# A change to a kernel

A Trainium2 kernel in Tile. Each change is traced through the code before it is run; then its result is given, and at the end why.

## The inputs

From the reference program:

~~~python
kernel_name = 'mk_decoder_postln_d4_seqx_r8_d5ea24'
~~~

The reference program's inputs, by name, type and shape:

~~~text
x: float32 [32, 64, 128]
ctx_1024: float32 [32, 64, 128]
mask_1x1xSxS2_bk0: bool [1, 1, 64, 64]
mask_Bx1x1xS2_ik0: int32 [32, 1, 1, 64]
mask_1x1xSxS2_ik0: int32 [1, 1, 64, 64]
L0_attn_wq: float32 [128, 128]
L0_attn_bq: float32 [128]
L0_attn_wk: float32 [128, 128]
L0_attn_bk: float32 [128]
L0_attn_wv: float32 [128, 128]
L0_attn_bv: float32 [128]
L0_attn_wo: float32 [128, 128]
L0_attn_bo: float32 [128]
L0_xattn_Wq_c: float32 [128, 128]
L0_xattn_bq_c: float32 [128]
L0_xattn_Wk_s: float32 [128, 128]
L0_xattn_bk_s: float32 [128]
L0_xattn_Wv_s: float32 [128, 128]
L0_xattn_bv_s: float32 [128]
L0_xattn_Wq_s: float32 [128, 128]
L0_xattn_bq_s: float32 [128]
L0_xattn_Wk_c: float32 [128, 128]
L0_xattn_bk_c: float32 [128]
L0_xattn_Wv_c: float32 [128, 128]
L0_xattn_bv_c: float32 [128]
L0_xattn_Wg: float32 [128, 256]
L0_xattn_bg: float32 [128]
L0_ffn_wqkv: float32 [2, 128, 1536]
L0_ffn_q_scale: float32 [2, 64]
L0_ffn_k_scale: float32 [2, 64]
L0_ffn_wo: float32 [2, 512, 128]
L0_ffn_ln_g: float32 [2, 128]
L0_ffn_ln_b: float32 [2, 128]
L0_ffn_w1: float32 [2, 128, 682]
L0_ffn_b1: float32 [2, 682]
L0_ffn_w2: float32 [2, 341, 128]
L0_ffn_b2: float32 [2, 128]
L1_attn_wq: float32 [1024, 128]
L1_attn_w_kv_down: float32 [64, 128]
L1_attn_w_k_up: float32 [1024, 64]
L1_attn_w_v_up: float32 [1024, 64]
L1_attn_wo: float32 [128, 1024]
L1_xattn_Wq: float32 [128, 128]
L1_xattn_Wk: float32 [128, 128]
L1_xattn_Wv: float32 [128, 128]
L1_xattn_Wo: float32 [128, 128]
L1_xattn_bo: float32 [128]
L1_ffn_Wr: float32 [8, 128]
L1_ffn_br: float32 [8]
L1_ffn_W1: float32 [8, 512, 128]
L1_ffn_b1: float32 [8, 512]
L1_ffn_W2: float32 [8, 128, 512]
L1_ffn_b2: float32 [8, 128]
L2_attn_Wq: float32 [128, 128]
L2_attn_bq: float32 [128]
L2_attn_Wk: float32 [128, 128]
L2_attn_bk: float32 [128]
L2_attn_Wv: float32 [128, 128]
L2_attn_bv: float32 [128]
L2_attn_Wo: float32 [128, 128]
L2_attn_bo: float32 [128]
L2_xattn_Wq: float32 [128, 128]
L2_xattn_bq: float32 [128]
L2_xattn_Wk: float32 [128, 128]
L2_xattn_bk: float32 [128]
L2_xattn_Wv: float32 [128, 128]
L2_xattn_bv: float32 [128]
L2_xattn_Wo: float32 [128, 128]
L2_xattn_bo: float32 [128]
L2_ffn_gate_w: float32 [128, 8]
L2_ffn_gate_b: float32 [8]
L2_ffn_w1: float32 [8, 128, 512]
L2_ffn_b1: float32 [8, 512]
L2_ffn_w2: float32 [8, 512, 128]
L2_ffn_b2: float32 [8, 128]
L3_attn_Wq: float32 [128, 128]
L3_attn_bq: float32 [128]
L3_attn_Wk: float32 [128, 128]
L3_attn_bk: float32 [128]
L3_attn_Wv: float32 [128, 128]
L3_attn_bv: float32 [128]
L3_attn_Wo: float32 [128, 128]
L3_attn_bo: float32 [128]
L3_attn_token_positions: int32 [256]
L3_xattn_Wq: float32 [128, 128]
L3_xattn_bq: float32 [128]
L3_xattn_Wk: float32 [128, 128]
L3_xattn_bk: float32 [128]
L3_xattn_Wv: float32 [128, 128]
L3_xattn_bv: float32 [128]
L3_ffn_kernel: bfloat16 [128, 128]
L3_ffn_input_scale: float32 [1]
L3_ffn_kernel_scale: float32 [1]
L3_ffn_bias: bfloat16 [128]
~~~

## The kernel

This version passes the check below. Parts that the changes do not touch are left out, as marked.

~~~python
import math
from contextlib import ExitStack
import ml_dtypes
import numpy as np
import concourse.bass as bass
import concourse.tile as tile
from concourse import mybir
from concourse._compat import with_exitstack
F32 = mybir.dt.float32
BF16 = mybir.dt.bfloat16
I32 = mybir.dt.int32
U8 = mybir.dt.uint8
U32 = mybir.dt.uint32
AF = mybir.ActivationFunctionType
ALU = mybir.AluOpType
AX = mybir.AxisListType
P = 128
B, S, D = 32, 64, 128
NT = B * S
NBLK = 4
TB = NT // NBLK
BPB = B // NBLK
TPB = TB // P
# ... lines 24 to 32 stand in the diff
MASKED = -float(2.0**66)
EPS = 1e-5
def _constants():
# ... lines 36 to 39 left out
    c["ident2"] = (p[:, None] % 64 == p[None, :] % 64).astype(f)
    q, k = p % 64, np.arange(64)
    c["causal"] = np.where(k[None, :] <= q[:, None], f(0), f(MASKED)).astype(f)
    c["head4"] = ((p[:, None] % 32) // 8 == np.arange(4)[None, :]).astype(f)
# ... lines 44 to 52 stand in the diff
        (f(2.0) * np.arange(4, dtype=f) / f(8) * f(math.log(10000.0))).astype(f)
    )
    th3 = pos[:, None] * (f(1.0) / f(10000.0) ** (np.arange(0, 8, 2, dtype=f) / f(8)))
    for name, th in (("r0", th0), ("r3", th3)):
        th = th.astype(f)[:, (p % 8) // 2].T
        cos, sin = np.cos(th), np.sin(th) * sgn8
        s8 = f(1.0 / math.sqrt(8))
# ... lines 60 to 68 left out
    half = np.arange(0, 64, 2, dtype=f)
    base = (half + f(0.4 * 64)) / f(1.4 * 64)
# ... lines 71 to 90 left out
        self.rows, self.n, self.at, self.pieces = rows, 0, {}, []
# ... lines 92 to 94 left out
        self.at[name] = (self.n, a.shape[1], a.shape[0])
# ... lines 96 to 102 left out
def _packs(i):
# ... lines 104 to 106 left out
    def pack(name, **pieces):
        packs[name] = pk = _Pack(P)
        for n, a in pieces.items():
# ... lines 110 to 116 stand in the diff
    def attn8(name, pre, names, rope=False, bias=True, out=True):
        wq, wk, wv, wo = (np.asarray(i[pre + n]) for n in names[:3] + (names[3] if out else names[2],))
        pc = dict(wq=wq.T, wk=wk.T, wv=wv.T)
# ... lines 120 to 166 left out
    row = lambda v: np.asarray(v).reshape(1, -1)
# ... lines 168 to 183 left out
    at = {n: pk.at for n, pk in packs.items()}
# ... lines 185 to 210 left out
def bc(ap, axis, n):
    ap = ap.unsqueeze(axis)
    shape = list(ap.shape)
    shape[axis] = n
    return ap.to_broadcast(shape)
# ... lines 216 to 218 left out
    def at(self, step, place, f):
        self.work.setdefault((step, place), []).append(f)
# ... lines 221 to 224 left out
class Decoder:
    def __init__(self, ctx, tc, ins, at, out):
        self.tc, self.nc, self.ins, self.at, self.out = tc, tc.nc, ins, at, out
        pool = lambda name, **k: ctx.enter_context(tc.tile_pool(name=name, bufs=1, **k))
        self.keep, self.work = pool("keep"), None
# ... lines 230 to 236 stand in the diff
        n = 1024 if tag == "S" else 512
        return self.psum.tile([P, n], F32, tag=tag, name=name, bufs=self.BUFS8[tag])
    def sb(self, shape, tag, bufs, dt=F32):
        return self.work.tile(shape, dt, tag=tag, name=tag, bufs=bufs)
    def q2(self, shape, name, dt=F32):
        return self.work.tile(shape, dt, tag="q2", name=name, bufs=self.NQ[0])
    def q4(self, shape, name, dt=F32):
        return self.work.tile(shape, dt, tag="q4", name=name, bufs=self.NQ[1])
    def const(self, shape, name, dt=F32, bufs=1):
        return self.keep.tile(shape, dt, tag=name, name=name, bufs=bufs)
    def once(self, shape, name, dt=F32):
        return self.sb(shape, name, 1, dt)
    def load(self, tile_, src):
        self.nc.sync.dma_start(tile_, src)
    ROTATING = dict(
# ... lines 252 to 254 left out
    def load_pack(self, name):
        n = self.ins[name].shape[1]
        tag, bufs = self.ROTATING.get(name, ("w_" + name, 1))
        t = self.keep.tile([P, n], F32, tag=tag, name="w_" + name, bufs=bufs)
        src = self.ins[name]
        if src.shape[0] == 1:
            src = src[0].partition_broadcast(P)
        self.load(t[:, :n], src)
        return {k: t[:r if r > 1 else P, o : o + w] for k, (o, w, r) in self.at[name].items()}
    def mm(self, out, lhsT, rhs, start=True, stop=True):
        self.nc.tensor.matmul(out, lhsT=lhsT, rhs=rhs, start=start, stop=stop)
    def tt(self, out, a, b, op, eng=None):
        (eng or self.nc.vector).tensor_tensor(out=out, in0=a, in1=b, op=op)
# ... lines 268 to 280 stand in the diff
            if b == 0:
                self.rows = self.load_pack("rows")
# ... lines 283 to 292 left out
        self.alibi = self.const([P, 2048], "alibi", BF16)
# ... lines 294 to 297 left out
        self.ident = self.c["ident"]
        self.ident2 = self.const([P, P], "ident2", BF16)
        nc.vector.tensor_copy(self.ident2, self.c["ident2"])
        self.identb = self.const([P, P], "identb", BF16)
        nc.vector.tensor_copy(self.identb, self.c["ident"])
        self.causal = self.const([P, 64], "causal", BF16)
# ... lines 304 to 315 stand in the diff
        for n in range(2):
            v = self.const([P, BPB, 8, 2, 9], f"v8_{n}")
            nc.gpsimd.memset(v, 0.0)
# ... lines 319 to 334 stand in the diff
        nc.gpsimd.tensor_scalar(r[:, :n], var, EPS, None, ALU.add)
        self.tt(r[:, :n], r[:, :n], self.nhalf[:, :n], ALU.pow, nc.gpsimd)
        return r
    def layernorm(self, z, last=False):
        nc = self.nc
        st = self.sb([P, TPB, 6], "bnst", 3)
# ... lines 341 to 353 left out
    def transposed(self, x):
        ps = self.ps("M", "xTps")
        for t in range(TPB):
            self.nc.tensor.transpose(ps[:, t * P : (t + 1) * P], x[:, t, :], self.ident)
        xT = self.const([P, TB], "xT", bufs=6)
        self.nc.scalar.copy(xT, ps)
        return xT
    def residual(self, x, row):
# ... lines 362 to 368 stand in the diff
        for t in range(TPB):
# ... lines 370 to 376 stand in the diff
                eng.tensor_scalar(
                    x[:, t, :], z[:, t, :], mv[:, t, 0:1], r[:, t : t + 1], ALU.subtract, ALU.mult
                )
        else:
            nb = self.sb([P, TPB], "nb", 3)
# ... lines 382 to 388 stand in the diff
            self.nc.tensor.transpose(ps[:, t * P : (t + 1) * P], self.xt[blk][:, t, :], self.ident)
        xT = self.const([P, TB], "xT", bufs=6)
        self.nc.scalar.copy(xT, ps)
        self.xT[blk] = xT
# ... lines 393 to 445 left out
        ps = self.ps8("S", "s8")
# ... lines 447 to 476 left out
    def attn8_turn(self, pr):
        flat = pr.rearrange("p h k -> p (h k)")
        out = []
        for h in range(2):
            ps = self.ps8("G", "ptps").rearrange("p (n q) -> p n q", q=P)
            for j in range(4):
                c = (4 * h + j) * P
                self.nc.tensor.transpose(ps[:, j, :], flat[:, c : c + P], self.ident)
            o = self.q2([P, 4, P], "pT")
# ... lines 486 to 492 stand in the diff
        def start():
            w = setup["w"] = self.w[name]
            setup["row"] = row
            if has_out and "bv" in w:
                ps = self.ps8("G", "bvps")
                self.mm(ps[:, 0:D], w["bv"].to_broadcast([P, P]), w["wo"])
                setup["row"] = self.sb([P, D], "borow", 2)
                self.tt(setup["row"], ps[:, 0:D], row, ALU.add)
            if rope is None and "bq" in w:
# ... lines 502 to 508 stand in the diff
            m, gg = divmod(n, 2)
            blk, pp = divmod(m, 2)
            prs[n] = self.attn8_scores(blk, pp, gg, prep[blk][0], mask)
        def turn(n):
            pTs[n] = self.attn8_turn(prs.pop(n))
        def values(n):
# ... lines 515 to 540 left out
        def turn_a(m):
            ps = self.ps8("G", "aT")
            a = os_.pop(m)
            for i in range(2):
                nc.tensor.transpose(ps[:, i * P : (i + 1) * P], a[:, i, :], self.ident)
            aT = self.sb([P, 2, P], "aT", 2)
            nc.scalar.copy(aT, ps[:, 0:256].rearrange("p (n q) -> p n q", q=P))
            os_[m] = aT
        def out(m):
# ... lines 550 to 554 left out
            if has_out:
                ps = self.ps8("G", "y8")
                aT = os_.pop(m)
                for j in range(2):
                    self.mm(ps[:, j * D : (j + 1) * D], aT[:, j, :], setup["w"]["wo"])
                self.tt(z, ps[:, 0:256].rearrange("p (t d) -> p t d", d=D), x, ALU.add)
# ... lines 561 to 584 stand in the diff
        st, cols = [{} for _ in range(NBLK)], {}
        def start():
            w = self.w[name]
            for n, b, f in (("hbg", "bg", 0.5), ("bqc", "bqc", s), ("bqs", "bqs", s)):
                cols[n] = self.once([P, 1], "c_" + n)
                nc.vector.tensor_scalar(cols[n], w[b], f, None, ALU.mult)
        def project(blk):
            w = self.w[name]
            xT, cT = self.xT[blk], self.ctxT[blk]
# ... lines 594 to 601 left out
        def values(blk):
            w = self.w[name]
            xT, cT = self.xT[blk], self.ctxT[blk]
# ... lines 605 to 612 left out
        def score(blk):
# ... lines 614 to 664 left out
        for blk in range(NBLK):
# ... lines 666 to 688 left out
        ps = self.ps8("S", "s64")
# ... lines 690 to 740 left out
        st = {}
        ys = {}
        def start(i):
            st[i] = project(i)
# ... lines 745 to 750 left out
        def score(i):
            (q, k), v = st[i]
            st[i] = (self.scores64(q, k, nh), v)
# ... lines 754 to 758 left out
        def values(i):
            pTs, v = st[i]
            st[i] = self.values64(pTs, v)
        def out(i):
            oT = st.pop(i)
            if i % 2 == 0:
                ys[i // 2] = self.ps8("G", "y64")
            y = ys[i // 2][:, (i % 2) * D : (i % 2 + 1) * D]
            w = wo(i)
            for m in range(nh):
                self.mm(y, oT[m // 4][:, m % 4, :], w[:, m * D : (m + 1) * D], m == 0, m == nh - 1)
            if i % 2:
                done(i, ys.pop(i // 2)[:, 0:256].rearrange("p (t d) -> p t d", d=D))
# ... lines 772 to 779 left out
        cur, tabs = {}, []
        def tables():
            for l in range(2):
                t = self.once([P, 256], f"xtab{l}")
                self.tt(t, self.c["xpos"], self.rows[f"qk{l}"], ALU.mult)
                tabs.append(t.rearrange("p (c s d) -> p c s d", c=2, d=64))
# ... lines 786 to 829 left out
        def turn(t1):
            qk = []
            for c in range(2):
                d = self.q2([P, 4, P], f"qk{c}")
                self.turned64(t1[:, 8 * c : 8 * c + 8, :], d)
                qk.append([d])
            return qk
# ... lines 837 to 907 left out
    def latent_attn(self, sp, base, name):
        nc = self.nc
        tab = self.c["r1"].rearrange("p (c s d) -> p c s d", c=2, d=64)
        lats, zs = {}, {}
# ... lines 912 to 943 left out
        def turn(qk):
            out = []
            for c in range(2):
                d = [self.q2([P, 4, P], f"qk{c}") for _ in range(2)]
                for h in range(2):
                    self.turned64(qk[c][:, 8 * h : 8 * h + 8, :], d[h])
                out.append(d)
            return out
        def done(i, y):
# ... lines 953 to 960 left out
        for blk in range(NBLK):
            sp.at(base + 4 * blk - 1, 7, lambda blk=blk: latent(blk))
            sp.at(base + 4 * blk + 9, 3, lambda blk=blk: self.turn_x(blk))
    def route(self, blk, wr, br, oh, gate=None):
        nc = self.nc
        ps = self.ps8("G", "rps")[:, 0 : TPB * 8].rearrange("p (t e) -> p t e", e=8)
# ... lines 967 to 972 left out
        if gate is not None:
# ... lines 974 to 980 left out
            nc.vector.tensor_reduce(mx, lg, AX.X, ALU.max)
        rank = bc(self.c["rank8"], 1, TPB)
        self.tt(lg, lg, bc(mx, 2, 8), ALU.is_equal)
        self.tt(lg, lg, rank, ALU.mult)
# ... lines 985 to 1066 stand in the diff
            ends = [self.once([P, 8], f"ends{i}") for i in range(2)]
            cur = size
            for i, n in enumerate((1, 2, 4)):
                new = ends[i % 2]
# ... lines 1071 to 1108 stand in the diff
            for c in range(4):
                self.mm(ps[:, c, :], wt[:, c * P : (c + 1) * P], st[j])
            h = self.q2([P, 4, P], "hs")
# ... lines 1112 to 1118 left out
        def second(j):
            h, wt = st.pop(j), wts.pop(j)
            ps = self.ps8("G", "yps")
            for c in range(4):
# ... lines 1123 to 1216 stand in the diff
            for c in range(4):
# ... lines 1218 to 1256 stand in the diff
        for r in range(2):
            self.load(m8[64 * r : 64 * r + 64, :], self.ins["m1"])
        self.mask1 = self.const([P, S], "mask1", BF16)
# ... lines 1260 to 1269 left out
        self.mask3 = self.const([P, B // 2, S], "mask3", BF16)
# ... lines 1271 to 1292 left out
    def to_e4m3fn(self, dst, v, n):
        nc = self.nc
        m = self.q2([P, n], "em")
        nc.vector.tensor_scalar(m.bitcast(I32), v.bitcast(I32), 0x7F800000, None, ALU.bitwise_and)
        nc.vector.tensor_scalar(m, m, 2.0**-6, 1.5 * 2.0**20, ALU.max, ALU.mult)
        self.tt(v, v, m, ALU.add)
# ... lines 1299 to 1305 stand in the diff
        def weights():
            kin = self.once([P, D], "kin", BF16)
            self.load(kin, self.ins["l3f_k"])
# ... lines 1309 to 1315 left out
        def rounded(blk):
            xb = self.q2([P, TB], "xb", BF16)
            nc.scalar.copy(xb, self.xT[blk])
            q = xq[blk] = self.q2([P, TB], "xq", BF16)
            self.to_e4m3fn(q, self.quotient(xb, k["in"], TB), TB)
        def product(blk):
# ... lines 1322 to 1327 left out
            self.tt(yb, yb, bc(k["bias"], 1, TPB), ALU.add)
            z = self.q2([P, TPB, D], "z")
# ... lines 1330 to 1341 stand in the diff
    k.setup()
    rows = k.rows
    x, c = (lambda b: k.xT[b]), (lambda b: k.ctxT[b])
    s8 = 1.0 / math.sqrt(8)
# ... lines 1346 to 1353 stand in the diff
    k.local_transformer(sp, n, ("l0f0", "l0f1"))
    late(sp, n + 9, "l0f1")
# ... lines 1356 to 1388 stand in the diff
        tc.manual_schedule(engines={mybir.EngineType.PE}),
    ):
        sp.run()
def kernel(**inputs):
    import concourse.bacc as bacc
    from concourse.bass_utils import run_bass_kernel_spmd
    arrays, at = _host(inputs)
    nc = bacc.Bacc("TRN2", target_bir_lowering=False, num_devices=1)
    ins = {
# ... lines 1398 to 1405 left out
~~~

## The check

Each version is built for the chip and then run in the instruction-level simulator with its race detector on. The run must end, and the outputs must be finite and agree with the reference within bounds. A version can fail by a data race, a semaphore race, a deadlock, NaN or inf, wrong values, a read of memory that it has not written, or a refusal by the build. The simulator fills memory that was never written with NaN and refuses most reads of bytes that still belong to an earlier tile. Tile gives a tile its slot at its first write; tiles of one tag take their slots in the order in which the code first writes them, while other ready work may be reordered; a deadlock over slots is found when the kernel is built.

## Change 1, to the kernel above

~~~diff
--- before.py
+++ after.py
@@ -24,9 +24,9 @@
 CAP = 80
 NEXP = 8
 NTT = NT // P
-HT = NTT // 2
-HTL = HT + NEXP - 1
-SLOTS = HTL * P
+NTL = NTT + NEXP - 1
+XR = D + 4
+SORTED = NEXP * NT + NEXP * P - P
 EROW = 2 * 4 * P + 4 + P
 HID = 341
 HCH = ((0, 128), (128, 128), (256, 85))
@@ -44,9 +44,12 @@
     c["shift"] = ((p[:, None] + 1 == p[None, :]) & (p[None, :] % 64 != 0)).astype(f)
     c["tri"] = (p[:, None] <= p[None, :]).astype(f)
     c["rank8"] = np.broadcast_to(f(8) - np.arange(8, dtype=f), (P, 8))
-    c["ebase"] = np.broadcast_to(np.arange(8, dtype=f) * f(CAP), (P, 8))
-    c["first"] = np.broadcast_to(np.arange(HTL, dtype=f) * f(P), (P, HTL))
-    c["row"] = p[:, None].astype(f)
+    e = np.arange(8, dtype=f)
+    c["base1"] = np.broadcast_to((e * f(NT) - f(1)) / f(P), (P, 8))
+    c["base2"] = np.broadcast_to((e * f(CAP) - f(1)) / f(P), (P, 8))
+    c["last2"] = np.broadcast_to(e * f(CAP) + f(CAP - 1), (P, 8))
+    c["first"] = np.broadcast_to(np.arange(NTL, dtype=f) * f(P), (P, NTL))
+    c["token"] = (np.arange(NTT)[None, :] * P + p[:, None]).astype(f)
     pos = np.arange(S, dtype=f)
     sgn8 = np.where(p % 2 == 0, f(-1), f(1))[:, None]
     th0 = pos[:, None] / np.exp(
@@ -110,7 +113,7 @@
             pk.add(n, a)
     cst = _constants()
     first = ("ident", "ident2", "causal", "head4", "r0")
-    late = ("first", "row", "ebase", "rank8", "tri")
+    late = ("first", "base1", "base2", "last2", "token", "rank8", "tri")
     pack("const0", **{n: cst[n] for n in first})
     pack("const1", **{n: v for n, v in cst.items() if n not in first + late})
     pack("const2", **{n: cst[n] for n in late})
@@ -230,7 +233,7 @@
         self.psum = None
     BUFS = dict(S=2, PT=2, O=1, Y=1, M=2)
     BUFS8 = dict(S=2, G=4)
-    NQ = (27, 10)
+    NQ = (26, 10)
     def ps(self, tag, name):
         return self.psum.tile([P, 512], F32, tag=tag, name=name, bufs=self.BUFS[tag])
     def ps8(self, tag, name):
@@ -268,13 +271,13 @@
     def setup(self):
         nc = self.nc
         self.c = self.load_pack("const0")
-        self.xt, self.xT = [], []
+        self.xt, self.xT, self.xfull = [], [], [None] * NBLK
         w = {}
         w["l0a"] = self.load_pack("l0a")
         for b in range(NBLK):
             xT = self.const([P, TB], "xT", bufs=6)
             self.load(xT, self.ins["xT"][:, b * TB : (b + 1) * TB])
-            x = self.const([P, TPB, D], "x", bufs=6)
+            x = self.const([P, TPB, XR], "x", bufs=6)[:, :, 0:D]
             self.load(x, self.ins["x"][:, b * TPB : (b + 1) * TPB, :])
             self.xT.append(xT)
             self.xt.append(x)
@@ -304,12 +307,11 @@
         nc.vector.tensor_copy(self.causal, self.c["causal"])
         self.ones = self.const([P, P], "ones")
         nc.gpsimd.memset(self.ones, 1.0)
-        self.sorted_x, self.sorted_y, self.chosen_x, self.chosen_y = (
-            [self.tc.dram_tile([n, D], F32, name=f"{name}{h}") for h in range(2)]
-            for n, name in (
-                (SLOTS, "sorted_x"), (SLOTS, "sorted_y"), (NEXP * CAP, "chosen_x"), (NEXP * CAP, "chosen_y"),
-            )
-        )
+        self.tokens = self.const([P, NTT], "tokens", I32)
+        nc.vector.tensor_copy(self.tokens, self.c["token"])
+        self.sorted_x = self.tc.dram_tile([SORTED, XR], F32, name="sorted_x")
+        self.chosen_x = self.tc.dram_tile([NEXP * CAP, XR], F32, name="chosen_x")
+        self.token_y = [self.tc.dram_tile([NT, D], F32, name=f"token_y{i}") for i in range(2)]
         self.nhalf = self.const([P, 64], "nhalf")
         nc.gpsimd.memset(self.nhalf, -0.5)
         self.v8 = []
@@ -319,16 +321,22 @@
             nc.gpsimd.memset(v[0:64, :, :, 0, 8:9], 1.0)
             nc.gpsimd.memset(v[64:128, :, :, 1, 8:9], 1.0)
             self.v8.append(v)
-    def clear(self):
+    def clear(self, sp, first):
         self.cleared = []
-        zero = self.q2([P, 4, D], "zero")
-        self.nc.gpsimd.memset(zero, 0.0)
-        for dst in self.sorted_x + self.chosen_x:
-            n = dst.shape[0] // P
-            v = dst.rearrange("(p n) d -> p n d", n=n)
-            for g in range(0, n, 4):
-                m = min(4, n - g)
-                self.cleared.append(self.nc.sync.dma_start(v[:, g : g + m, :], zero[:, 0:m, :]).ins)
+        zero = {}
+        def start():
+            z = zero[0] = self.q2([P, 3, XR], "zero")
+            self.nc.gpsimd.memset(z, 0.0)
+            self.nc.gpsimd.memset(z.bitcast(I32)[:, :, D:], 1 << 16)
+        def part(dst, o, n, m, d):
+            v = dst[o : o + P * n * m, :].rearrange("(p n m) d -> p n m d", n=n, m=m)
+            i = self.nc.sync.dma_start(v, bc(zero[0][:, 0:m, 0:d], 1, n))
+            self.cleared.append(i.ins)
+        sp.at(first, 7, start)
+        parts = [(self.sorted_x, i * P * 15, 5, 3, XR) for i in range(9)]
+        parts += [(self.chosen_x, 0, 5, 1, XR), (self.token_y[1], 0, 16, 1, D)]
+        for i, p in enumerate(parts):
+            sp.at(first + 1 + 2 * i, 7, lambda p=p: part(*p))
     def rstd(self, var, n):
         nc = self.nc
         r = self.sb([P, TPB], "rstd", 4)
@@ -362,7 +370,7 @@
         r = self.q2([P, TPB, D], "resid")
         self.tt(r, x, bc(row, 1, TPB), ALU.add, self.nc.gpsimd)
         return r
-    def norm(self, blk, z, pool=True):
+    def norm(self, blk, z, pool=True, number=False):
         nc = self.nc
         st = self.sb([P, TPB, 6], "bnst", 3)
         mv = self.sb([P, TPB, 2], "bnmv", 3)
@@ -370,7 +378,10 @@
             nc.vector.bn_stats(st[:, t, :], z[:, t, :])
             nc.vector.bn_aggr(mv[:, t, :], st[:, t, :])
         r = self.rstd(mv[:, :, 1], TPB)
-        x = self.const([P, TPB, D], "x", bufs=6)
+        full = self.const([P, TPB, XR], "x", bufs=6)
+        x = full[:, :, 0:D]
+        if number:
+            nc.gpsimd.tensor_copy(full.bitcast(I32)[:, :, D:], bc(self.tokens[:, blk * TPB : (blk + 1) * TPB], 2, XR - D))
         if pool is None or pool:
             eng = nc.gpsimd if pool else nc.vector
             for t in range(TPB):
@@ -382,7 +393,7 @@
             nc.vector.scalar_tensor_tensor(nb, mv[:, :, 0], -1.0, r[:, 0:TPB], ALU.mult, ALU.mult)
             for t in range(TPB):
                 nc.scalar.activation(x[:, t, :], z[:, t, :], AF.Identity, bias=nb[:, t : t + 1], scale=r[:, t : t + 1])
-        self.xt[blk], self.xT[blk] = x, None
+        self.xt[blk], self.xT[blk], self.xfull[blk] = x, None, full
     def turn_x(self, blk):
         ps = self.ps8("G", "xTps")
         for t in range(TPB):
@@ -486,7 +497,7 @@
             self.nc.scalar.copy(o, ps)
             out.append(o)
         return out
-    def attn8(self, sp, at, name, src=None, rope=None, scale=1.0, row=None, mask=(None, None), has_out=True, prep_at={}):
+    def attn8(self, sp, base, name, src=None, rope=None, scale=1.0, row=None, mask=(None, None), has_out=True, number=False):
         nc = self.nc
         src = src or (lambda b: self.xT[b])
         setup, prep, prs, pTs, os_, zs, rs = {}, {}, {}, {}, {}, {}, {}
@@ -502,7 +513,7 @@
                 setup["bqs"] = self.sb([P, 1], "bqs", 2)
                 nc.vector.tensor_scalar(setup["bqs"], w["bq"], scale, None, ALU.mult)
         def prepare(blk, i):
-            if blk not in prep:
+            if i == 0:
                 prep[blk] = self.attn8_prep(blk, setup["w"], src, rope, scale, setup.get("bqs"))
             prep[blk][1][i]()
         def score(n):
@@ -561,24 +572,20 @@
             else:
                 self.tt(z, os_.pop(m), x, ALU.add, nc.gpsimd)
             if i == 1:
-                self.norm(blk, zs.pop(blk))
-        sp.at(min(at) - 4, 3, start)
-        for blk, first in enumerate(at):
-            steps = prep_at.get(blk, [None] * 3)
+                self.norm(blk, zs.pop(blk), None if number and blk == NBLK - 1 else True, number)
+        sp.at(base - 4, 3, start)
+        for blk in range(NBLK):
             for i in range(3):
-                step, place = steps[i] or (first - 4 + i, 4)
-                sp.at(step, place, lambda blk=blk, i=i: prepare(blk, i))
-            for u in range(4):
-                n = 4 * blk + u
-                sp.at(first + u, 0, lambda n=n: score(n))
-                sp.at(first + u + 2, 2, lambda n=n: turn(n))
-                sp.at(first + u + 2, 5, lambda n=n: values(n))
-            for u in range(2):
-                m = 2 * blk + u
-                if has_out:
-                    sp.at(first + 2 * u + 4, 1, lambda m=m: turn_a(m))
-                sp.at(first + 2 * u + 4, 3, lambda m=m: out(m))
-            sp.at(first + 8, 6, lambda blk=blk: self.turn_x(blk))
+                sp.at(base + 4 * blk - 4 + i, 4, lambda blk=blk, i=i: prepare(blk, i))
+            sp.at(base + 4 * blk + 8, 6, lambda blk=blk: self.turn_x(blk))
+        for n in range(4 * NBLK):
+            sp.at(base + n, 0, lambda n=n: score(n))
+            sp.at(base + n + 2, 2, lambda n=n: turn(n))
+            sp.at(base + n + 2, 5, lambda n=n: values(n))
+        for m in range(2 * NBLK):
+            if has_out:
+                sp.at(base + 2 * m + 4, 1, lambda m=m: turn_a(m))
+            sp.at(base + 2 * m + 4, 3, lambda m=m: out(m))
     def gated_xattn(self, sp, base, name):
         nc = self.nc
         s = 1.0 / math.sqrt(D)
@@ -985,82 +992,90 @@
         rk = self.sb([P, TPB], "rmx", 4)
         nc.vector.tensor_reduce(rk, lg, AX.X, ALU.max)
         self.tt(oh, rank, bc(rk, 2, 8), ALU.is_equal)
-    def expert_slots(self, n):
+    def expert_slot(self, n):
         if not hasattr(self, "slots_w"):
             self.slots_w = [self.keep.tile([P, 3 * EROW], F32, tag="wbig", name=f"wexp{i}", bufs=2) for i in range(2)]
-            self.used_w = 0
-        t = self.slots_w[self.used_w // 3 % 2]
-        o = self.used_w % 3 * EROW
-        self.used_w += 1
+            self.taken_w = self.freed_w = 0
+        assert self.taken_w < self.freed_w + 6
+        t = self.slots_w[self.taken_w // 3 % 2]
+        o = self.taken_w % 3 * EROW
+        self.taken_w += 1
         return t[:, o : o + n]
-    def ranks(self, oh):
-        nc = self.nc
-        ohf = oh.rearrange("p t e -> p (t e)")
+    def free_slot(self):
+        self.freed_w += 1
+    def rank(self, st, blk, base):
+        nc = self.nc
+        t = slice(blk * TPB, (blk + 1) * TPB)
+        oh = st["oh"][:, t, :].rearrange("p t e -> p (t e)")
+        n = TPB * NEXP
         ps = self.ps8("G", "inc")
-        n = HT * NEXP
-        v = lambda a: a.rearrange("p (t e) -> p t e", e=8)
-        self.mm(ps[:, 0:n], self.c["tri"], ohf)
-        self.mm(ps[:, n : 2 * n], self.ones, ohf)
-        inc, tot = v(ps[:, 0:n]), v(ps[:, n : 2 * n])
-        sums = [self.once([P, HT, 8], f"sums{i}") for i in range(2)]
-        tots = self.once([P, HT, 8], "tots")
-        nc.scalar.copy(tots, tot)
-        cur = tots
-        for i, m in enumerate((1, 2, 4)):
-            new = sums[i % 2]
-            nc.gpsimd.tensor_copy(new[:, 0:m, :], cur[:, 0:m, :])
-            self.tt(new[:, m:HT, :], cur[:, m:HT, :], cur[:, 0 : HT - m, :], ALU.add)
-            cur = new
-        pos = self.once([P, HT, 8], "pos")
-        self.tt(pos, inc, tots, ALU.subtract)
-        self.tt(pos, pos, cur, ALU.add)
-        return pos, cur[:, HT - 1, :]
-    def slots(self, pos, oh, first):
-        nc = self.nc
-        self.tt(pos, pos, bc(first, 1, HT), ALU.add)
-        self.tt(pos, pos, oh, ALU.mult)
-        slot = self.once([P, HT], "slot_f")
-        nc.vector.tensor_reduce(slot, pos, AX.X, ALU.add)
-        at = self.sb([P, HT], "slot", 2, U32)
-        nc.vector.tensor_scalar(at, slot, -1.0, None, ALU.add)
-        return at
-    def scatter(self, dst, blks, at, bound=None):
-        done = []
-        for t in range(HT):
-            i = self.nc.gpsimd.indirect_dma_start(
-                dst, bass.IndirectOffsetOnAxis(at[:, t : t + 1], 0), self.xt[blks[t // TPB]][:, t % TPB, :], None,
-                bounds_check=bound, oob_is_err=False,
-            )
-            for d in done:
-                self.tc.declare_no_dep(i.ins, d, reason="rows of different tokens")
-            self.after(i.ins, self.cleared)
-            done.append(i.ins)
-        return done
+        self.mm(ps[:, 0:n], self.c["tri"], oh, True, False)
+        for i in range(1, TPB):
+            self.mm(ps[:, 8 * i : n], self.ones, oh[:, 0 : n - 8 * i], False, False)
+        if blk:
+            self.mm(ps[:, 0:n], self.ones, bc(st["sum"], 1, TPB), False, False)
+        self.mm(ps[:, 0:n], self.ones, bc(base, 1, TPB), False, True)
+        return ps[:, 0:n].rearrange("p (t e) -> p t e", e=8)
+    def tally(self, st, blk):
+        nc = self.nc
+        oh = st["oh"][:, blk * TPB : (blk + 1) * TPB, :].rearrange("p t e -> p e t")
+        new = self.sb([P, 8], "esum", 3)
+        nc.vector.tensor_reduce(new, oh, AX.X, ALU.add)
+        if blk:
+            self.tt(new, new, st["sum"], ALU.add)
+        st["sum"] = new
+    def rows_of(self, st, blk, pos):
+        nc = self.nc
+        oh = st["oh"][:, blk * TPB : (blk + 1) * TPB, :]
+        own = self.sb([P, TPB, 8], "own", 2)
+        self.tt(own, pos, oh, ALU.mult)
+        slot = self.sb([P, TPB], "slot_f", 2)
+        nc.vector.tensor_reduce(slot, own, AX.X, ALU.add)
+        at = st["at", blk] = self.sb([P, TPB], "slot", 3, U32)
+        nc.vector.tensor_copy(at, slot)
+    def scatter(self, dst, src, at, done, behind, bound):
+        i = self.nc.gpsimd.indirect_dma_start(
+            dst, bass.IndirectOffsetOnAxis(at, 0), src, None, bounds_check=bound, oob_is_err=False
+        ).ins
+        for d in done:
+            self.tc.declare_no_dep(i, d, reason="rows of different tokens")
+        self.after(i, behind)
+        done.append(i)
     def after(self, ins, done):
         dep = mybir.DependencyInfo(mybir.DependencyClass.Sync, mybir.DependencyReason.DATA)
         for d in done:
             self.tc.add_manual_dep(ins, d.name, dep, reason="rows of all tokens")
     def load_after(self, tile_, src, done):
-        self.after(self.nc.sync.dma_start(tile_, src).ins, done)
-    def gather(self, dst, src, at, t, bound=None):
-        self.nc.gpsimd.indirect_dma_start(
-            dst, None, src, bass.IndirectOffsetOnAxis(at[:, t : t + 1], 0), bounds_check=bound, oob_is_err=False
+        self.last = self.nc.sync.dma_start(tile_, src).ins
+        self.after(self.last, done)
+    def spread_block(self, st, blk, t, dst, bound):
+        self.scatter(
+            dst, self.xfull[blk][:, t, :], st["at", blk][:, t : t + 1], st["done"], self.cleared, bound
         )
-    def sorted_experts(self, sp, half, name, routed, places, back):
-        nc = self.nc
-        blks = (2 * half, 2 * half + 1)
-        sx, sy = self.sorted_x[half], self.sorted_y[half]
-        k, wts, xg, st, ys = {}, {}, {}, {}, {}
-        def route(i):
-            if i == 0:
-                k["oh"] = self.sb([P, HT, 8], "oh_all", 2)
-            w = self.w[name]
-            self.route(blks[i], w["wr"], self.rows["l1f_br"], k["oh"][:, i * TPB : (i + 1) * TPB, :])
-        def begin():
-            oh = k["oh"]
-            pos, count = self.ranks(oh)
+    def sorted_experts(self, sp, name, ready, tiles, back):
+        nc = self.nc
+        k = dict(done=[], y=[])
+        wts, xg, st, ys, z = {}, {}, {}, {}, {}
+        AHEAD = 6
+        def route(blk):
+            if blk == 0:
+                k["oh"] = self.once([P, NTT, 8], "oh_all")
+            self.route(
+                blk, self.w[name]["wr"], self.rows["l1f_br"], k["oh"][:, blk * TPB : (blk + 1) * TPB, :]
+            )
+        def place(blk):
+            self.rows_of(k, blk, self.rank(k, blk, self.c["base1"]))
+            if blk < NBLK - 1:
+                self.tally(k, blk)
+        def scatter(blk, t):
+            self.spread_block(k, blk, t, self.sorted_x, None)
+        def tables():
+            ps = self.ps8("G", "cnt")
+            self.mm(ps[:, 0:8], self.ones, k["sum"], True, False)
+            for t in range(NTT - TPB, NTT):
+                self.mm(ps[:, 0:8], self.ones, k["oh"][:, t, :], False, t == NTT - 1)
             whole = self.once([P, 8], "whole", I32)
-            nc.vector.tensor_scalar(whole, count, 127.0, None, ALU.add)
+            nc.vector.tensor_scalar(whole, ps[:, 0:8], 127.0, None, ALU.add)
             nc.vector.tensor_scalar(whole, whole, 7, 7, ALU.logical_shift_right, ALU.logical_shift_left)
             size = self.once([P, 8], "size")
             nc.vector.tensor_copy(size, whole)
@@ -1071,38 +1086,45 @@
                 nc.vector.tensor_copy(new[:, 0:n], cur[:, 0:n])
                 self.tt(new[:, n:8], cur[:, n:8], cur[:, 0 : 8 - n], ALU.add)
                 cur = new
-            first = self.once([P, 8], "firsts")
-            self.tt(first, cur, size, ALU.subtract)
-            k["at"] = self.slots(pos, oh, first)
-            done = self.scatter(sx, blks, k["at"])
-            past = self.once([P, HTL, 8], "past")
-            self.tt(past, bc(cur, 1, HTL), bc(self.c["first"], 2, 8), ALU.is_le)
-            ex = self.once([P, HTL], "expert")
+            past = self.once([P, NTL, 8], "past")
+            self.tt(past, bc(cur, 1, NTL), bc(self.c["first"], 2, 8), ALU.is_le)
+            table = k["table"] = self.once([P, 2, NTL], "tiles", I32)
+            ex = self.once([P, NTL], "expert")
             nc.vector.tensor_reduce(ex, past, AX.X, ALU.add)
-            nc.vector.tensor_scalar(ex, ex, float(NEXP - 1), float(P), ALU.min, ALU.mult)
-            k["rows"] = self.sb([P, HTL], "wrows", 2, U32)
-            nc.vector.tensor_scalar(k["rows"], ex, self.c["row"], None, ALU.add)
-            for j in range(AHEAD):
+            nc.vector.tensor_scalar(table[:, 0, :], ex, float(NEXP - 1), float(P), ALU.min, ALU.mult)
+            jump = self.once([P, 8], "jump")
+            nc.vector.tensor_scalar(jump, size, -1.0, float(NT), ALU.mult, ALU.add)
+            self.tt(past, past, bc(jump, 1, NTL), ALU.mult)
+            nc.vector.tensor_reduce(ex, past, AX.X, ALU.add)
+            self.tt(table[:, 1, :], ex, self.c["first"], ALU.add)
+            for j in range(4):
                 weights(j)
-            for g in range(0, HTL, 4):
-                n = min(4, HTL - g)
-                xg[g // 4] = t = self.q2([P, 4, D], "xsorted")
-                self.load_after(t[:, 0:n, :], sx[g * P : (g + n) * P, :].rearrange("(n p) d -> p n d", p=P), done)
-        AHEAD = 5
+            for j in range(4):
+                tokens(j)
+            for j in range(4, AHEAD):
+                weights(j)
+                tokens(j)
+        def number(i, j, most):
+            return nc.values_load(
+                k["table"][0:1, i, j : j + 1], engines=[mybir.EngineType.SP], min_val=0, max_val=most,
+                skip_runtime_bounds_check_because="experts are at most 7 and a tile's rows follow from counts of all tokens",
+            )
         def weights(j):
-            if j < HTL:
-                wts[j] = self.expert_slots(EROW)
-                self.gather(wts[j], self.ins["l1f_w"], k["rows"], j)
-        def turn(g):
-            n = min(4, HTL - 4 * g)
-            t = xg.pop(g)
+            if j < NTL:
+                wts[j] = self.expert_slot(EROW)
+                self.load(wts[j], self.ins["l1f_w"][bass.ds(number(0, j, (NEXP - 1) * P), P), :])
+        def tokens(j):
+            if j < NTL:
+                if j % 3 == 0:
+                    xg[j // 3] = self.q2([P, 3, XR], "xsorted")
+                row = number(1, j, SORTED - P)
+                self.load_after(xg[j // 3][:, j % 3, :], self.sorted_x[bass.ds(row, P), :], k["done"])
+        def turn(j):
             ps = self.ps8("G", "xsT")
-            for i in range(n):
-                nc.tensor.transpose(ps[:, i * P : (i + 1) * P], t[:, i, :], self.ident)
-            xT = self.q2([P, 4, P], "xsT")
-            nc.scalar.copy(xT[:, 0:n, :], ps[:, 0 : n * P].rearrange("p (n q) -> p n q", q=P))
-            for i in range(n):
-                st[4 * g + i] = xT[:, i, :]
+            nc.tensor.transpose(ps[:, 0:P], xg[j // 3][:, j % 3, 0:D], self.ident)
+            xT = self.sb([P, P], "xsT", 3)
+            nc.scalar.copy(xT, ps[:, 0:P])
+            st[j] = xT
         def hidden(j):
             ps = self.ps8("G", "hps").rearrange("p (c n) -> p c n", n=P)
             wt = wts[j]
@@ -1123,94 +1145,97 @@
                 self.mm(ps[:, 0:D], h[:, c, :], wt[:, (4 + c) * P : (5 + c) * P], c == 0, c == 3)
             if j % 4 == 0:
                 ys[j // 4] = self.q2([P, 4, D], "ysorted")
-            y = ys[j // 4]
-            self.tt(y[:, j % 4, :], ps[:, 0:D], wt[:, 8 * P + 4 :], ALU.add)
-            if j % 4 == 3 or j == HTL - 1:
-                g, n = j // 4 * 4, j % 4 + 1
-                self.load(sy[g * P : (g + n) * P, :].rearrange("(n p) d -> p n d", p=P), y[:, 0:n, :])
+            y = ys[j // 4][:, j % 4, :]
+            self.tt(y, ps[:, 0:D], wt[:, 8 * P + 4 :], ALU.add)
+            at = xg[j // 3].bitcast(U32)[:, j % 3, D : D + 1]
+            self.scatter(self.token_y[0], y, at, k["y"], [], NT - 1)
+            self.free_slot()
             weights(j + AHEAD)
+            tokens(j + AHEAD)
         def tile_(j):
             if j == 0:
                 turn(0)
-            if j % 4 == 2 and j + 2 < HTL:
-                turn(j // 4 + 1)
+                turn(1)
+            if j + 2 < NTL:
+                turn(j + 2)
             hidden(j)
             if j:
                 second(j - 1)
-            if j == HTL - 1:
+            if j == NTL - 1:
                 second(j)
-        def rows_back(i):
-            b = blks[i]
-            z = self.q2([P, TPB, D], "z")
+        def rows_back():
+            for b in range(NBLK):
+                z[b] = self.q2([P, TPB, D], "z")
+                self.load_after(z[b], self.token_rows(0, b), k["y"])
+            self.held = [self.last]
+        def added(b):
+            self.tt(z[b], z[b], self.xt[b], ALU.add)
+            self.norm(b, z.pop(b), False)
+        for b in range(NBLK):
+            sp.at(ready[b], 7, lambda b=b: route(b))
+            sp.at(*((ready[b] + 1, 0.5) if b < NBLK - 1 else (ready[b], 8)), lambda b=b: place(b))
             for t in range(TPB):
-                self.gather(z[:, t, :], sy, k["at"], i * TPB + t)
-            self.tt(z, z, self.xt[b], ALU.add)
-            self.norm(b, z, False)
-        for i in range(2):
-            sp.at(routed[i], 7, lambda i=i: route(i))
-            sp.at(back, 0.3, lambda i=i: rows_back(i))
-            sp.at(back + 1, 6, lambda i=i: self.turn_x(blks[i]))
-        sp.at(routed[1] + 1, 3.2, begin)
-        for j, (step, place) in enumerate(places):
-            sp.at(step, place, lambda j=j: tile_(j))
-    def capacity_experts(self, sp, half, name, routed, places, back):
-        nc = self.nc
-        blks = (2 * half, 2 * half + 1)
-        cx, cy = self.chosen_x[half], self.chosen_y[half]
+                at = (ready[b] + 1 + t // 2, 2 + t % 2 * 3) if b < NBLK - 1 else (ready[b], 8)
+                sp.at(*at, lambda b=b, t=t: scatter(b, t))
+            sp.at(*back[b], lambda b=b: added(b))
+            sp.at(back[b][0], back[b][1] + 0.1, lambda b=b: self.turn_x(b))
+        sp.at(ready[3], 8.1, tables)
+        for j, at in enumerate(tiles):
+            sp.at(*at, lambda j=j: tile_(j))
+        sp.at(tiles[-1][0], tiles[-1][1] + 0.05, rows_back)
+    def token_rows(self, i, b):
+        return self.token_y[i][b * TB : (b + 1) * TB, :].rearrange("(t p) d -> p t d", p=P)
+    def capacity_experts(self, sp, name, ready, fetched, tiles, back):
+        nc = self.nc
+        k = dict(done=[], y=[])
+        wts, xg, st, ys, z = {}, {}, {}, {}, {}
+        AHEAD = 6
         NS = NEXP * CAP
-        k, wts, xg, st, hs, ys = {}, {}, {}, {}, {}, {}
-        AHEAD = 5
-        groups = ((0, 1, 2), (3, 4, 5), (6, 7))
-        def route(i):
-            if i == 0:
-                k["oh"] = self.sb([P, HT, 8], "oh_all", 2)
-                k["gate"] = self.sb([P, HT], "gate_all", 2)
-            t = slice(i * TPB, (i + 1) * TPB)
-            self.route(blks[i], self.w[name]["wr"], self.rows["l2f_br"], k["oh"][:, t, :], k["gate"][:, t])
-        def begin():
-            oh = k["oh"]
-            pos, count = self.ranks(oh)
-            if half == 0:
-                self.taken = self.once([P, 8], "taken")
-                nc.vector.tensor_copy(self.taken, count)
-            else:
-                self.tt(pos, pos, bc(self.taken, 1, HT), ALU.add)
-            over = self.once([P, HT, 8], "over")
-            nc.vector.tensor_scalar(over, pos, float(CAP), 65536.0, ALU.is_gt, ALU.mult)
-            self.tt(pos, pos, over, ALU.add)
-            k["at"] = self.slots(pos, oh, self.c["ebase"])
-            for e in range(AHEAD):
-                weights(e)
-            done = self.scatter(cx, blks, k["at"], NS - 1)
-            for g in range(2):
-                xg[g] = self.q2([P, 4, D], "chosen")
-                self.load_after(xg[g][0:CAP], cx[4 * g * CAP : 4 * (g + 1) * CAP, :].rearrange("(e p) d -> p e d", p=CAP), done)
+        def route(blk):
+            if blk == 0:
+                k["oh"] = self.once([P, NTT, 8], "oh_all")
+                k["gate"] = self.once([P, NTT], "gate_all")
+            t = slice(blk * TPB, (blk + 1) * TPB)
+            self.route(blk, self.w[name]["wr"], self.rows["l2f_br"], k["oh"][:, t, :], k["gate"][:, t])
+        def place(blk):
+            ps = self.rank(k, blk, self.c["base2"])
+            over = self.sb([P, TPB, 8], "over", 2)
+            self.tt(over, ps, bc(self.c["last2"], 1, TPB), ALU.is_gt)
+            pos = self.sb([P, TPB, 8], "pos", 2)
+            nc.vector.scalar_tensor_tensor(pos, over, 65536.0, ps, ALU.mult, ALU.add)
+            self.rows_of(k, blk, pos)
+            if blk < NBLK - 1:
+                self.tally(k, blk)
+        def scatter(blk, t):
+            self.spread_block(k, blk, t, self.chosen_x, NS - 1)
+        def loads():
+            v = self.chosen_x.rearrange("(e p) d -> p e d", p=CAP)
+            for g in range(0, NEXP, 3):
+                n = min(3, NEXP - g)
+                xg[g // 3] = self.q2([P, 3, XR], "chosen")
+                self.load_after(xg[g // 3][0:CAP, 0:n, :], v[:, g : g + n, :], k["done"])
         def weights(e):
             if e < NEXP:
-                w = wts[e] = self.expert_slots(8 * P + D)
-                self.load(w[:, 0 : 4 * P], self.ins[name + "_w1"][e])
-                self.load(w[:, 4 * P : 8 * P].rearrange("p (c d) -> p c d", d=P), self.ins[name + "_w2"][e])
-                self.load(w[0:CAP, 8 * P :], self.ins[name + "_b2"][0, e * D : (e + 1) * D].partition_broadcast(CAP))
-        def turn(g):
-            t = xg.pop(g)
+                w = wts[e] = self.expert_slot(8 * P + D)
+                for part, src in (
+                    (w[:, 0 : 4 * P], self.ins[name + "_w1"][e]),
+                    (w[:, 4 * P : 8 * P].rearrange("p (c d) -> p c d", d=P), self.ins[name + "_w2"][e]),
+                    (w[0:CAP, 8 * P :], self.ins[name + "_b2"][0, e * D : (e + 1) * D].partition_broadcast(CAP)),
+                ):
+                    self.load_after(part, src, self.held)
+        def turn(e):
             ps = self.ps8("G", "xsT")
-            for i in range(4):
-                nc.tensor.transpose(ps[:, i * CAP : (i + 1) * CAP], t[0:CAP, i, :], self.ident[0:CAP, 0:CAP])
-            xT = self.q2([P, 4, CAP], "xsT")
-            nc.scalar.copy(xT, ps[:, 0 : 4 * CAP].rearrange("p (n q) -> p n q", q=CAP))
-            for i in range(4):
-                st[4 * g + i] = xT[:, i, :]
+            nc.tensor.transpose(ps[:, 0:CAP], xg[e // 3][0:CAP, e % 3, 0:D], self.ident[0:CAP, 0:CAP])
+            st[e] = self.sb([P, P], "xsT", 3)[:, 0:CAP]
+            nc.scalar.copy(st[e], ps[:, 0:CAP])
         def hidden(e):
             hp = self.ps8("G", "hps")[:, 0 : 4 * CAP].rearrange("p (c n) -> p c n", n=CAP)
             for c in range(4):
                 self.mm(hp[:, c, :], wts[e][:, c * P : (c + 1) * P], st[e])
-            g = [g for g in groups if e in g][0]
-            if e == g[0]:
-                hs[g] = self.q4([P, len(g), 4, CAP], "hs")
-            h = st[e] = hs[g][:, e - g[0]]
+            h = self.q2([P, 4, CAP], "hs")
             self.tt(h, hp, bc(self.w[name]["b1"][:, 4 * e : 4 * e + 4], 2, CAP), ALU.add)
-            if e == g[-1]:
-                nc.scalar.activation(hs[g], hs[g], AF.Gelu_apprx_tanh)
+            nc.scalar.activation(h, h, AF.Gelu_apprx_tanh)
+            st[e] = h
         def second(e):
             h, w = st.pop(e), wts.pop(e)
             ep = self.ps8("G", "eps")[0:CAP, 0:D]
@@ -1218,39 +1243,48 @@
                 self.mm(ep, h[:, c, :], w[:, (4 + c) * P : (5 + c) * P], c == 0, c == 3)
             if e % 4 == 0:
                 ys[e // 4] = self.q2([P, 4, D], "eo")
-            y = ys[e // 4]
-            self.tt(y[0:CAP, e % 4, :], ep, w[0:CAP, 8 * P :], ALU.add)
-            if e % 4 == 3:
-                self.load(cy[(e - 3) * CAP : (e + 1) * CAP, :].rearrange("(e p) d -> p e d", p=CAP), y[0:CAP])
+            y = ys[e // 4][0:CAP, e % 4, :]
+            self.tt(y, ep, w[0:CAP, 8 * P :], ALU.add)
+            at = xg[e // 3].bitcast(U32)[0:CAP, e % 3, D : D + 1]
+            self.scatter(self.token_y[1], y, at, k["y"], self.cleared, NT - 1)
+            self.free_slot()
             weights(e + AHEAD)
-        def tile_(j):
-            if j in (0, 2):
-                turn(j // 2)
-            order = ((0,), (1,), (2,), (3, 0), (4, 1), (5, 2), (6, 3), (7, 4))
-            for i, e in enumerate(order[j]):
-                (second if i else hidden)(e)
-            if j == NEXP - 1:
-                for e in (5, 6, 7):
-                    second(e)
-        def rows_back(i):
-            b = blks[i]
-            y = self.q2([P, TPB, D], "ychosen")
-            nc.gpsimd.memset(y, 0.0)
-            z = self.q2([P, TPB, D], "z")
+        def tile_(e):
+            if e == 0:
+                turn(0)
+                turn(1)
+            if e + 2 < NEXP:
+                turn(e + 2)
+            hidden(e)
+            if e:
+                second(e - 1)
+            if e == NEXP - 1:
+                second(e)
+        def rows_back():
+            for b in range(NBLK):
+                z[b] = self.q2([P, TPB, D], "z")
+                self.load_after(z[b], self.token_rows(1, b), k["y"])
+        def added(b):
             for t in range(TPB):
-                n = i * TPB + t
-                self.gather(y[:, t, :], cy, k["at"], n, NS - 1)
+                n = b * TPB + t
                 nc.vector.scalar_tensor_tensor(
-                    z[:, t, :], y[:, t, :], k["gate"][:, n : n + 1], self.xt[b][:, t, :], ALU.mult, ALU.add
+                    z[b][:, t, :], z[b][:, t, :], k["gate"][:, n : n + 1], self.xt[b][:, t, :], ALU.mult, ALU.add
                 )
-            self.norm(b, z, False)
-        for i in range(2):
-            sp.at(routed[i], 7, lambda i=i: route(i))
-            sp.at(back, 0.3, lambda i=i: rows_back(i))
-            sp.at(back + 1, 6, lambda i=i: self.turn_x(blks[i]))
-        sp.at(routed[1] + 1, 3.2, begin)
-        for j, (step, place) in enumerate(places):
-            sp.at(step, place, lambda j=j: tile_(j))
+            self.norm(b, z.pop(b), False)
+        for e in range(AHEAD):
+            sp.at(*fetched, lambda e=e: weights(e))
+        for b in range(NBLK):
+            sp.at(ready[b], 7, lambda b=b: route(b))
+            sp.at(*((ready[b] + 1, 0.5) if b < NBLK - 1 else (ready[b], 8)), lambda b=b: place(b))
+            for t in range(TPB):
+                at = (ready[b] + 1 + t // 2, 2 + t % 2 * 3) if b < NBLK - 1 else (ready[b], 8)
+                sp.at(*at, lambda b=b, t=t: scatter(b, t))
+            sp.at(*back[b], lambda b=b: added(b))
+            sp.at(back[b][0], back[b][1] + 0.1, lambda b=b: self.turn_x(b))
+        sp.at(ready[3], 8.1, loads)
+        for e, at in enumerate(tiles):
+            sp.at(*at, lambda e=e: tile_(e))
+        sp.at(tiles[-1][0], tiles[-1][1] + 0.05, rows_back)
     def masks(self):
         nc = self.nc
         m8 = self.q2([P, S], "m1_u8", U8)
@@ -1299,7 +1333,7 @@
         self.tt(v, v, m, ALU.subtract)
         nc.vector.tensor_scalar(m, v, 7.3e35, 0.0, ALU.mult, ALU.mult)
         self.tt(dst, v, m, ALU.add)
-    def fp8_linear(self, sp, at):
+    def fp8_linear(self, sp, base):
         nc = self.nc
         k, xq = {}, {}
         o = self.out.rearrange("(t p) d -> p t d", p=P)
@@ -1330,12 +1364,10 @@
             self.tt(z, yb, self.xt[blk], ALU.add)
             self.norm(blk, z, None)
             nc.sync.dma_start(o[:, blk * TPB : (blk + 1) * TPB, :], self.xt[blk])
-        sp.at(min(at) - 8, 6, weights)
-        for blk, step in enumerate(at):
-            sp.at(step, 7, lambda blk=blk: rounded(blk))
-            sp.at(step + 1, 7, lambda blk=blk: product(blk))
-def spread(step, counts):
-    return [(step + i, 0.5 + 5.0 * (j + 0.5) / n) for i, n in enumerate(counts) for j in range(n)]
+        sp.at(base - 8, 6, weights)
+        for blk in range(NBLK):
+            sp.at(base + 4 * blk, 7, lambda blk=blk: rounded(blk))
+            sp.at(base + 4 * blk + 1, 7, lambda blk=blk: product(blk))
 @with_exitstack
 def decoder_kernel(ctx: ExitStack, tc: tile.TileContext, ins, at, out):
     k = Decoder(ctx, tc, ins, at, out)
@@ -1346,8 +1378,8 @@
     late = lambda sp, step, name: sp.at(step, 0, lambda: k.w.update({name: k.load_pack(name)}))
     sp = Steps()
     sp.at(18, 7, k.masks)
-    sp.at(20, 7, k.clear)
-    k.attn8(sp, (0, 4, 8, 12), "l0a", rope=k.c["r0"], row=rows["l0a_bo"], mask=("all", "causal"))
+    k.clear(sp, 34)
+    k.attn8(sp, 0, "l0a", rope=k.c["r0"], row=rows["l0a_bo"], mask=("all", "causal"))
     k.gated_xattn(sp, 14, "l0x")
     late(sp, 14, "l2x")
     n = 14 + 9
@@ -1356,33 +1388,27 @@
     k.latent_attn(sp, n + 32, "l1a")
     late(sp, n + 28, "l1a")
     n = n + 48
-    k.attn8(sp, (n, n + 4, n + 8, n + 12), "l1x", c, scale=s8, row=rows["l1x_bo"], mask=("all", "mask1"))
-    k.sorted_experts(sp, 0, "l1f", (n + 8, n + 12), spread(n + 17, (2, 3, 4, 4, 2)), n + 22)
-    n = n + 24
-    soon = lambda step: [(step, 7), (step, 7.1), (step, 7.2)]
-    then = lambda step: [(step - 1, 7), None, None]
-    k.attn8(
-        sp, (n, n + 4, n + 17, n + 21), "l2a", scale=s8, row=rows["l2a_bo"], mask=("heads", "alibi"),
-        prep_at={0: soon(n - 1)},
-    )
-    late(sp, n, "l3a")
-    k.sorted_experts(sp, 1, "l1f", (n - 8, n - 4), spread(n + 1, (2,) * 7 + (1,)), n + 9)
-    at = (n + 9, n + 13, n + 26, n + 30)
-    k.attn8(sp, at, "l2x", c, scale=s8, row=rows["l2x_bo"], prep_at={b: then(at[b]) for b in range(NBLK)})
-    late(sp, n + 32, "l3x")
-    k.capacity_experts(sp, 0, "l2f", (n + 17, n + 21), spread(n + 26, (2,) * 4), n + 30)
-    n = n + 34
-    k.attn8(
-        sp, (n, n + 4, n + 17, n + 21), "l3a", rope=k.c["r3"], row=rows["l3a_bo"], mask=("all", "causal"),
-        prep_at={b: [(n + o, 7), (n + o + 1, 4), (n + o + 2, 4)] for b, o in ((0, -3), (2, 14))},
-    )
-    k.capacity_experts(sp, 1, "l2f", (n, n + 4), spread(n + 9, (2,) * 4), n + 13)
-    at = (n + 9, n + 13, n + 26, n + 30)
-    k.attn8(
-        sp, at, "l3x", c, scale=s8, row=rows["l3x_bv"], mask=("batch", "mask3"), has_out=False,
-        prep_at={b: then(at[b]) for b in range(NBLK)},
-    )
-    k.fp8_linear(sp, [a + 8 for a in at])
+    k.attn8(sp, n, "l1x", c, scale=s8, row=rows["l1x_bo"], mask=("all", "mask1"), number=True)
+    ready = [n + 8 + 4 * b for b in range(NBLK)]
+    n = n + 21
+    tiles = [(n, 0.1 + 0.1 * j) for j in range(NTL)]
+    n = n + 4
+    back = [(n - 4, 3.5), (n, 2), (n + 2, 6), (n + 4, 6)]
+    k.sorted_experts(sp, "l1f", ready, tiles, back)
+    k.attn8(sp, n, "l2a", scale=s8, row=rows["l2a_bo"], mask=("heads", "alibi"))
+    k.attn8(sp, n + 16, "l2x", c, scale=s8, row=rows["l2x_bo"], number=True)
+    late(sp, n + 12, "l3a")
+    late(sp, n + 28, "l3x")
+    n = n + 16
+    ready = [n + 8 + 4 * b for b in range(NBLK)]
+    n = n + 21
+    tiles = [(n, 0.1 + 0.1 * j) for j in range(NEXP)]
+    n = n + 4
+    back = [(n - 4, 3.5), (n, 2), (n + 2, 6), (n + 4, 6)]
+    k.capacity_experts(sp, "l2f", ready, (n - 14, 7), tiles, back)
+    k.attn8(sp, n, "l3a", rope=k.c["r3"], row=rows["l3a_bo"], mask=("all", "causal"))
+    k.attn8(sp, n + 16, "l3x", c, scale=s8, row=rows["l3x_bv"], mask=("batch", "mask3"), has_out=False)
+    k.fp8_linear(sp, n + 16 + 9)
     with (
         tc.tile_pool(name="work", bufs=1) as k.work,
         tc.tile_pool(name="psum", bufs=1, space=bass.MemoryType.PSUM) as k.psum,
~~~

### Trace

1. Hunks in order.
 - Constants: `NTL`=23, `XR`=132, `SORTED`=17280; tables `base1`, `base2`, `last2`, `first`[23], `token`, moved into pack const2.
 - `NQ` falls from 27 to 26. The x tiles grow to [P,4,132] and `xfull` appears.
 - Setup: a `tokens` tile; DRAM tiles `sorted_x`, `chosen_x`, `token_y` x2.
 - `clear`: 11 DMAs over steps 35 to 55 from one q2 tile.
 - `norm` gains `number`, which writes columns 128 to 131.
 - `attn8`: uniform schedule from `base`.
 - Expert helpers: `expert_slot` counter, `rank` in one PSUM bank G, `tally`, `rows_of`, `scatter`.
 - `sorted_experts`: 23 tiles with run-time row numbers. `capacity_experts`: 8 tiles, results scattered by token.
 - `fp8_linear` and the driver: new steps.

2. Constants and setup. `nc.vector.tensor_copy(self.tokens, self.c["token"])` needs const2 in `self.c` by then. The lines that load const1 and const2 are left out, so this cannot be closed from print. The copy turns fp32 integers 0..2047 into I32, which is exact.

3. Clear coverage. The first nine parts each cover 128*5*3=1920 rows; 9*1920=17280=`SORTED`. `chosen_x`: 128*5*1=640=8*80. `token_y[1]`: 128*16=2048. The source `bc(zero[0][:, 0:m, 0:d], 1, n)` is [P,5,3,132], [P,5,1,132] and [P,16,1,128], matching each destination. A repeated source is allowed in a DMA, as the Trainium skill says under DMA rules; only a repeated destination is a hazard. Columns 128+ hold integer 65536, so empty rows carry a token above `NT - 1`. Both memsets are on GpSimd in SBUF.

4. The x tiles. Does a scatter read unwritten columns? `self.xfull[blk][:, t, :]` spans 132 columns. In `norm`, `number` writes `full.bitcast(I32)[:, :, D:]` from `bc(self.tokens[...], 2, 4)`, shape [P,4,4], and the normalised values fill 0..127. `number=True` is passed for l1x and l2x, which precede the two expert layers. Setup's x leaves the tail unwritten, but its `xfull` is None and is never scattered. Closed.

5. `rank`, by hand. n=32. The first matmul, start=True, covers columns 0..31 with `tri`; then i=1..3 add `ones` times earlier one-hots into columns 8i..31; the previous sum follows for blk>0; last, `ones` times base. The Trainium skill states that a first_mm matmul clears the bits and later matmuls add where a bit is set; here the first one sets all 32 columns, so every later subset adds. One group per G tile, so no other group clears it. Base: 128*(e*2048-1)/128=e*2048-1, exact in binary. Expert 0, first token: 1-1=0. Expert 7, last possible: 2048+14335=16383, below 17280.

6. `tally` ordering. `place(0)` ranks with no sum, then sets it; `place(1)` reads block 0's sum and then replaces it with 0+1; `place(3)` reads 0..2 and does not tally. `tables` adds `k["sum"]` and one-hots t=12..15, so all 16 are counted once. Three `esum` buffers suffice, since each old sum is read before the next but one.

7. Operand rules. `own`: PSUM times SBUF. `over`: PSUM against `last2`. `scalar_tensor_tensor(pos, over, 65536.0, ps, ...)`: SBUF and PSUM. `whole` reads PSUM alone. No instruction has two PSUM tensor inputs, and no GpSimd instruction touches PSUM; `rows_of` in the sorted layer reads PSUM on VectorE.

8. Tile tables. For a tile in expert e, past sums NT-size over earlier experts: row = first_j - start_e + e*2048. For trailing tiles, past is 8 everywhere: row=16384+first-total. total is at least 2048 and first at most 2816, so the largest row is 17152, equal to `SORTED - P`. Expert row is min(ex,7)*128, at most 896, and 896+128=1024. Those trailing rows are cleared and carry token 65536, so the scatter skips them. Both bounds given to `values_load` hold.

9. Pipeline indices. `tables` loads weights and tokens 0..5, with xg[0] and xg[1]. tile_(0): turn 0, 1, 2, hidden 0. tile_(1): turn 3, hidden 1, second 0, which loads 6 and creates xg[2]. tile_(4): turn 6, already loaded. tile_(22): second 21, then 22. `xsT` has three buffers: at turn 3, st[0] was consumed by hidden 0. Expert slots: weight 6 asks taken 6 < freed 1+6. Capacity starts at taken=freed=23 and reaches 28 < 29. The physical index 23 -> tile 1, part 2 continues the ring.

10. Can a token be written by two unordered scatters? `declare_no_dep` drops the order between scatters of one list. A token has one sorted row, and each used row lies in one tile; empty rows are out of bounds. So rows are disjoint in `token_y[0]`, and likewise in `token_y[1]` for chosen tokens. Reads: `load_after(z[b], ..., k["y"])` waits for every scatter, 23 or 8. Token loads wait on `k["done"]`, all 16 scatters, placed at (ready[3],8) before `tables` at 8.1; every scatter waits on `self.cleared`, complete by step 55, before l1x's routing.

11. Are `token_y` reads fully written? `token_y[0]` gets all 2048 tokens. `token_y[1]` is zeroed, and its scatters wait on `self.cleared`; dropped tokens read zero. Capacity index and data use partitions 0..79, which `xg[...][0:CAP, 0:n, :]` loaded. Unfilled chosen rows have finite zero x and token 65536.

12. Schedule. With n the l2a base, tiles run at (n-4, 0.1..2.3), `rows_back` at 2.35, block 0 at 3.5 with its transpose at 3.6, and l2a's first prepare at (n-4,4). Blocks 1, 2, 3 finish at (n,2.1), (n+2,6.1), (n+4,6.1), ahead of prepares at (n,4), (n+4,4), (n+8,4). l2x prepares at n+12+4b,4 follow turn_x at n+8+4b,6. fp8 `rounded` at base l3x+9+4b follows turn_x at +8+4b. Capacity weights at l3a's n-14 follow the setting of `held`.

13. Slots and space. x is 6 deep for 4 live blocks, one replaced at a time. Live q2: about three xg, two ys, h, four z, and the zero tile earlier; well under 26, and the zero DMAs depend on nothing later. Growth: x +384, xsT +1536, past +256, table 184, constants about 160, own 256, others about 250, roughly 3.0 KiB. Removed: sums, tots, pos, taken, wrows, firsts about 1.2 KiB plus one q2 slot of at least 2 KiB. The net is close to zero.

14. Forecast. Nothing printed gives a fault. The riskiest new access is the unordered set of token scatters read back by `rows_back`; it is closed by `self.load_after(z[b], self.token_rows(0, b), k["y"])` together with the 65536 filler. The remaining doubts are unseen: the const2 load point and builder handling of 46 register values. A pass is expected.

Verdict before the run: it passes the check (chance of passing: 70 in 100).

### Result

The version passed the check. It also gave the right result on a Trainium2 chip.

## Why change 1 passed

A near version read memory that it had not written, or went out of bounds:

~~~text
RuntimeError: Attempt to read data for sbuf tensor x_8874 (id: 1121) accessed memory that's partially uninitialized
~~~

From that version to this one (the hunks that bear on the fault; 9 others are left out):

~~~diff
--- before.py
+++ after.py
@@ -382,5 +382,5 @@
         x = full[:, :, 0:D]
         if number:
-            nc.gpsimd.tensor_copy(full.bitcast(I32)[:, :, D], self.tokens[:, blk * TPB : (blk + 1) * TPB])
+            nc.gpsimd.tensor_copy(full.bitcast(I32)[:, :, D:], bc(self.tokens[:, blk * TPB : (blk + 1) * TPB], 2, XR - D))
         if pool is None or pool:
             eng = nc.gpsimd if pool else nc.vector
~~~

The near version broke at the numbered rows that are scattered. `spread_block` sends `self.xfull[blk][:, t, :]`, which is all `XR` = 132 columns of an x tile, while the normalised values fill only `x = full[:, :, 0:D]`, columns 0 to 127. Columns 128 to 131 therefore need their own writer before the scatter.

This version supplies it with `full.bitcast(I32)[:, :, D:]`, fed by `bc(self.tokens[...], 2, XR - D)`: four columns for each of the four token tiles. Both expert layers route blocks from an `attn8` called with `number=True`, so every scattered tile gets the tail.

The near version wrote `full.bitcast(I32)[:, :, D]`, one column. Columns 129 to 131 stayed unwritten, and its run stopped on `sbuf tensor x_8874` as "partially uninitialized". The message names the tensor but not the reader; the reader is likely the scatter, the printed access that takes all 132 columns.

The rule comes from the task's checker: a version can fail by a read of memory that it has not written. Only column 128 is later used as the row index, through `D : D + 1`.

The trace in hindsight. Step 4 decided it: it set the 132 columns read against columns 0 to 127 plus the tail writer, which is the place where the near version failed.

Step 10's "every scatter waits on `self.cleared`" is false: the 16 `spread_block` scatters of each expert layer and the 8 into `token_y[1]` do, but the 23 into `token_y[0]` pass `[]`. That is harmless, since all 2048 rows of `token_y[0]` are written by those scatters. The same step puts all 16 scatters at (ready[3],8), but only block 3's four stand there; the other twelve come earlier, at `(ready[b] + 1 + t // 2, 2 + t % 2 * 3)`, so all 16 still precede `tables`.

Step 13's "others about 250" is false: `tokens` 64, `esum` 96, `jump` 32 and `pos` 256 already make 448 bytes.

Step 2's load of const2 rested on left-out lines. The pass settles that doubt, and the one on 46 register values, for this version.

To carry over. When a tile is widened to carry an extra field and a DMA then sends the whole row, compare the columns the DMA reads with the columns written, padding included, for every tile that can reach it.
